# A change to a kernel

A Trainium2 kernel in Tile for eight cores. Each change is traced through the code before it is run; then its result is given, and at the end why.

## The inputs

From the reference program:

~~~python
kernel_name = 'mk_xattn_ffn_d1_seqx_r2_e29240'
~~~

The reference program's inputs, by name, type and shape, before any split over the cores:

~~~text
x: bfloat16 [16, 224, 512]
ctx_1024: bfloat16 [16, 750, 512]
L0_xattn_Wq: bfloat16 [512, 512]
L0_xattn_bq: bfloat16 [512]
L0_xattn_Wk: bfloat16 [512, 512]
L0_xattn_bk: bfloat16 [512]
L0_xattn_Wv: bfloat16 [512, 512]
L0_xattn_bv: bfloat16 [512]
L0_xattn_Wo: bfloat16 [512, 512]
L0_xattn_bo: bfloat16 [512]
L0_ffn_w_gate: bfloat16 [1408, 512]
L0_ffn_w_up: bfloat16 [1408, 512]
L0_ffn_w_down: bfloat16 [512, 1408]
~~~

## The kernel

This version passes the check below.

~~~python
import math
from contextlib import ExitStack
from concourse import bass, mybir
from concourse.masks import make_identity
from concourse.kernels.custom_comms.mesh import tile_mesh_allgather_device
BF = mybir.dt.bfloat16
F32 = mybir.dt.float32
I16 = mybir.dt.int16
I32 = mybir.dt.int32
A = mybir.AluOpType
AF = mybir.ActivationFunctionType
AX = mybir.AxisListType
NB, SQ, SK, D = 2, 224, 750, 512
TP = 112
KP = 125
NKT = 6
I = 1408
IH = 704
GROUPS = [list(range(8))]
SLOT = I + 6 * 128
LOOK = 3
SAFE = 2.0 ** 60
def input_shard_spec():
    all8 = ("core_a", "core_b", "hbm")
    quad = ("core_a", "core_b")
    return {
        "x": (all8, None, None),
        "ctx_1024": (all8, None, None),
        "L0_ffn_w_gate": ("hbm", quad),
        "L0_ffn_w_up": ("hbm", quad),
        "L0_ffn_w_down": (quad, "hbm"),
    }
def bcast(ap, n):
    return ap.unsqueeze(2).broadcast_to([ap.shape[0], ap.shape[1], n])
def kernel(tc, ins, outs):
    nc = tc.nc
    out = outs[0]
    PS = bass.MemoryType.PSUM
    with ExitStack() as stack:
        open_pool = lambda **k: stack.enter_context(tc.tile_pool(**k))
        cp = open_pool(name="const", bufs=1)
        wp = open_pool(name="work", bufs=2)
        psS = open_pool(name="pS", bufs=2, space=PS)
        psA = open_pool(name="pA", bufs=1, space=PS)
        psG = open_pool(name="pG", bufs=3, space=PS)
        early = ExitStack()
        ep = early.enter_context(tc.tile_pool(name="early", bufs=1))
        wnat = {}
        ctx = [ep.tile([KP, NKT, D], BF, name=f"ctx{b}") for b in range(NB)]
        xs = [cp.tile([TP, 2, D], BF, name=f"xin{b}") for b in range(NB)]
        def load_w(name, eng):
            t = ep.tile([128, 4, D], BF, name=f"nat_{name}")
            eng.dma_start(out=t[:], in_=ins[f"L0_xattn_{name}"][:, :].rearrange("(o p) c -> p o c", p=128))
            wnat[name] = t
        cview = [ins["ctx_1024"][b].rearrange("(t p) d -> p t d", p=KP) for b in range(NB)]
        xview = [ins["x"][b].rearrange("(t p) d -> p t d", p=TP) for b in range(NB)]
        for t in range(0, NKT, 2):
            nc.sync.dma_start(out=ctx[0][:, t:t + 2, :], in_=cview[0][:, t:t + 2, :])
        nc.scalar.dma_start(out=xs[0][:], in_=xview[0])
        load_w("Wk", nc.scalar)
        load_w("Wq", nc.sync)
        bias_nat = cp.tile([16, 128], BF, name="bias_nat")
        for i, n in enumerate(("bq", "bk", "bv", "bo")):
            nc.gpsimd.dma_start(
                out=bias_nat[4 * i:4 * i + 4, :], in_=ins[f"L0_xattn_{n}"].rearrange("(o p) -> o p", p=128)
            )
        bo_row = cp.tile([1, D], BF, name="bo_row")
        nc.gpsimd.dma_start(out=bo_row[:], in_=ins["L0_xattn_bo"].rearrange("(o p) -> o p", o=1))
        load_w("Wv", nc.sync)
        W = ep.tile([128, I + IH], BF, name="Wffn")
        wg, wu, wd = ins["L0_ffn_w_gate"], ins["L0_ffn_w_up"], ins["L0_ffn_w_down"]
        Wgu = W[:, 0:I].rearrange("p (t c) -> p t c", c=128)
        nc.sync.dma_start(out=Wgu[:, 0:5, :], in_=wg[0:640, :].rearrange("(t p) c -> p t c", p=128))
        nc.sync.dma_start(out=Wgu[0:64, 5, :], in_=wg[640:704, :])
        nc.sync.dma_start(out=Wgu[64:128, 5, :], in_=wu[0:64, :])
        nc.sync.dma_start(out=Wgu[:, 6:11, :], in_=wu[64:704, :].rearrange("(t p) c -> p t c", p=128))
        nc.sync.dma_start(out=W[:, I:I + IH], in_=wd[:, :])
        nc.sync.dma_start(out=ctx[1][:], in_=cview[1])
        nc.sync.dma_start(out=xs[1][:], in_=xview[1])
        load_w("Wo", nc.sync)
        ident = cp.tile([128, 128], BF, name="ident")
        make_identity(nc, ident[:])
        ones = cp.tile([128, 32], BF, name="ones")
        nc.vector.memset(ones[:], 1.0)
        ones_row = cp.tile([1, 128], BF, name="ones_row")
        nc.vector.memset(ones_row[:], 1.0)
        ones_f = cp.tile([128, 1], F32, name="ones_f")
        nc.vector.memset(ones_f[:], 1.0)
        mhalf = cp.tile([128, 2], F32, name="mhalf")
        nc.vector.memset(mhalf[:], -0.5)
        def evac(o, i, eng):
            if eng == "v":
                nc.vector.tensor_copy(o, i)
            else:
                nc.scalar.copy(o, i)
        WT = {}
        def transpose_w(name, pairs, eng):
            if name not in WT:
                WT[name] = cp.tile([128, 4, D], BF, name=f"T_{name}")
            t = WT[name]
            for o in pairs:
                ps = psG.tile([128, 4, 2, 128], BF, name="g")
                for o2 in range(2):
                    for c in range(4):
                        nc.tensor.transpose(ps[:, c, o2, :], wnat[name][:, o + o2, c * 128:(c + 1) * 128], ident[:])
                evac(t[:, :, o * 128:(o + 2) * 128], ps[:].rearrange("p c o k -> p c (o k)"), eng)
        ctxT = cp.tile([128, 4, NB * SK], BF, name="ctxT")
        def transpose_ctx(b, t, eng):
            ps = psG.tile([128, 4, 2, 128], BF, name="g")
            for t2 in range(2):
                for c in range(4):
                    nc.tensor.transpose(ps[:, c, t2, :KP], ctx[b][:, t + t2, c * 128:(c + 1) * 128], ident[:KP, :KP])
            evac(
                ctxT[:, :, b * SK + t * KP: b * SK + (t + 2) * KP].rearrange("p c (t k) -> p c t k", k=KP),
                ps[:, :, :, :KP], eng,
            )
        def layernorm(src, dst, n):
            st = wp.tile([TP, n, 6], F32, name="ln_st")
            mv = wp.tile([TP, n, 2], F32, name="ln_mv")
            rs = wp.tile([TP, n], F32, name="ln_rs")
            nm = wp.tile([TP, n], F32, name="ln_nm")
            for t in range(n):
                nc.vector.bn_stats(st[:, t, :], src(t))
                nc.vector.bn_aggr(mv[:, t, :], st[:, t, :])
            nc.vector.tensor_scalar(rs[:], mv[:, :, 1], 1e-5, None, A.add)
            nc.gpsimd.tensor_tensor(rs[:], rs[:], mhalf[:TP, :n], A.pow)
            nc.vector.scalar_tensor_tensor(nm[:], mv[:, :, 0], -1.0, rs[:], A.mult, A.mult)
            for t in range(n):
                nc.scalar.activation(dst(t), src(t), AF.Identity, bias=nm[:, t:t + 1], scale=rs[:, t:t + 1])
        QT = cp.tile([128, 4, NB * SQ], BF, name="QT")
        KT = cp.tile([128, 4, NB * SK], BF, name="KT")
        V = cp.tile([KP, NB * NKT, D], BF, name="V")
        biasT = cp.tile([128, 16], F32, name="biasT")
        xnT = {}
        def norm_x(b, eng):
            xn = wp.tile([TP, 2, D], BF, name="xn")
            layernorm(lambda t: xs[b][:, t, :], lambda t: xn[:, t, :], 2)
            ps = psG.tile([128, 4, 2, TP], BF, name="g")
            for t in range(2):
                for c in range(4):
                    nc.tensor.transpose(ps[:, c, t, :], xn[:, t, c * 128:(c + 1) * 128], ident[:TP, :TP])
            xnT[b] = wp.tile([128, 4, 2 * TP], BF, name="xnT")
            evac(xnT[b][:], ps[:].rearrange("p c t k -> p c (t k)"), eng)
        def biased(o, i, bias, eng):
            if eng == "a":
                nc.scalar.activation(o, i, AF.Identity, bias=bias)
            else:
                nc.vector.tensor_scalar(o, i, bias, None, A.add)
        def proj_q(b, os, eng):
            for o in os:
                pq = psG.tile([128, SQ], F32, name="g")
                for c in range(4):
                    nc.tensor.matmul(pq[:], WT["Wq"][:, c, o * 128:(o + 1) * 128], xnT[b][:, c, :], start=(c == 0), stop=(c == 3))
                biased(QT[:, o, b * SQ:(b + 1) * SQ], pq[:], biasT[:, o:o + 1], eng)
        def proj_k(b, o, eng):
            for n in range(2):
                s = b * SK + n * 375
                pk = psG.tile([128, 375], F32, name="g")
                for c in range(4):
                    nc.tensor.matmul(pk[:], WT["Wk"][:, c, o * 128:(o + 1) * 128], ctxT[:, c, s:s + 375], start=(c == 0), stop=(c == 3))
                biased(KT[:, o, s:s + 375], pk[:], biasT[:, 4 + o:5 + o], eng)
        def proj_v(b, t, eng):
            i = b * NKT + t
            pv = psG.tile([KP, D], F32, name="g")
            for c in range(4):
                nc.tensor.matmul(pv[:], ctxT[:, c, i * KP:(i + 1) * KP], WT["Wv"][:, c, :], start=(c == 0), stop=(c == 3))
            evac(V[:, i, :], pv[:], eng)
        nblk = (I + IH) // 16
        every = cp.tile([128, 8, SLOT], BF, name="every")
        w_am = ep.tile([128, nblk], F32, name="w_am")
        w_sc = ep.tile([128, nblk], F32, name="w_sc")
        w_rs = ep.tile([128, nblk], F32, name="w_rs")
        Wfq = ep.tile([128, I + IH], BF, name="W_q")
        Wb = W[:, :].rearrange("p (b k) -> p b k", k=16)
        def quant_weights(j):
            n3 = 44
            sl = slice(j * n3, (j + 1) * n3)
            am, sc, rs = w_am[:, sl], w_sc[:, sl], w_rs[:, sl]
            nc.vector.tensor_reduce(am, Wb[:, sl, :], AX.X, A.max, apply_absolute_value=True)
            nc.vector.tensor_scalar(sc, am, 1.0 / 6.0, 1e-12, A.mult, A.max)
            nc.vector.reciprocal(rs, sc)
            nc.vector.tensor_scalar(rs, rs, 1.0 - 2.0 ** -20, None, A.mult)
            v = ep.tile([128, n3, 16], F32, name="w_v")
            e = ep.tile([128, n3, 16], F32, name="w_e")
            nc.gpsimd.tensor_tensor(v[:], Wb[:, sl, :], bcast(rs, 16), A.mult)
            nc.vector.tensor_scalar(e[:].bitcast(I32), v[:].bitcast(I32), 0x7F800000, None, A.bitwise_and)
            nc.gpsimd.tensor_scalar(e[:], e[:], 1.0, 1.5 * 2.0 ** 22, A.max, A.mult)
            nc.gpsimd.tensor_tensor(v[:], v[:], e[:], A.add)
            nc.gpsimd.tensor_tensor(v[:], v[:], e[:], A.subtract)
            nc.gpsimd.tensor_tensor(
                Wfq[:, j * 704:(j + 1) * 704].rearrange("p (b k) -> p b k", k=16), v[:], bcast(sc, 16), A.mult
            )
        def share_weights():
            send = ep.tile([128, SLOT], BF, name="send")
            nc.gpsimd.memset(send[:, I + 5 * 128:], 0.0)
            for t0 in range(0, 16, 8):
                ps = psG.tile([128, 8, 128], BF, name="g")
                for t in range(8):
                    nc.tensor.transpose(ps[:, t, :], Wfq[:, (t0 + t) * 128:(t0 + t + 1) * 128], ident[:])
                evac(send[:, t0 * 128:(t0 + 8) * 128], ps[:].rearrange("p t k -> p (t k)"), "v")
            ps = psG.tile([64, 128], BF, name="g")
            nc.tensor.transpose(ps[:], Wfq[:, 2048:2112], ident[:])
            evac(send[0:64, 2048:2176], ps[:], "v")
            tile_mesh_allgather_device(tc, every[:], send[:], "R p f -> S p R f", replica_groups=GROUPS)
        OT = cp.tile([128, 4, NB * SQ], BF, name="OT")
        chk = cp.tile([128, 8], F32, name="chk")
        sscale = 1.0 / math.sqrt(32.0)
        units = [(b, o, kp) for b in range(NB) for o in range(4) for kp in range(3)]
        ptiles = {}
        avt = {}
        def emit_s(u):
            b, o, kp = units[u]
            ptiles[u] = []
            for pr in range(2):
                s = psS.tile([128, 2, D], F32, name="s")
                for kk in range(2):
                    kt = b * NKT + 2 * kp + kk
                    for j in range(2):
                        h = 2 * pr + j
                        nc.tensor.matmul(
                            s[:KP, j, kk * SQ:(kk + 1) * SQ],
                            KT[32 * h:32 * h + 32, o, kt * KP:(kt + 1) * KP],
                            QT[32 * h:32 * h + 32, o, b * SQ:(b + 1) * SQ],
                            start=True, stop=True,
                        )
                p = wp.tile([KP, 2, 2, SQ], BF, name="P", bufs=2 * LOOK + 3)
                nc.scalar.activation(
                    p[:].rearrange("p j k q -> p j (k q)"), s[:KP, :, 0:2 * SQ], AF.Exp, scale=sscale
                )
                ptiles[u].append(p)
        def emit_av(u):
            b, o, kp = units[u]
            if kp == 0:
                avt[b, o] = psA.tile([128, 2, SQ], F32, name="av")
            av = avt[b, o]
            P = ptiles.pop(u)
            for kk in range(2):
                kt = 2 * kp + kk
                for which in range(2):
                    for h in range(4):
                        col = (o * 4 + h) * 32
                        lhsT = V[:, b * NKT + kt, col:col + 32] if which == 0 else ones[:KP, :]
                        nc.tensor.matmul(
                            av[32 * h:32 * h + 32, which, :], lhsT, P[h // 2][:, h % 2, kk, :],
                            start=(kt == 0 and which == 0), stop=(kt == NKT - 1), skip_group_check=True,
                        )
            if kp == 2:
                rec = wp.tile([128, SQ], F32, name="rec")
                scr = wp.tile([128, SQ], F32, name="scr", bufs=1)
                nc.vector.reciprocal(rec[:], av[:, 1, :])
                nc.vector.tensor_tensor(OT[:, o, b * SQ:(b + 1) * SQ], av[:, 0, :], rec[:], A.mult)
                nc.vector.tensor_tensor_reduce(
                    scr[:], av[:, 1, :], rec[:], 1.0, 0.0, A.add, A.max, chk[:, 4 * b + o:4 * b + o + 1]
                )
        flag = cp.tile([1, 1], I32, name="flag")
        def emit_flag():
            good = wp.tile([128, 8], F32, name="good", bufs=1)
            gsum = wp.tile([128, 1], F32, name="gsum", bufs=1)
            nc.vector.tensor_scalar(good[:], chk[:], SAFE, None, A.is_lt)
            nc.vector.tensor_reduce(gsum[:], good[:], AX.X, A.add)
            pf = psG.tile([1, 1], F32, name="g")
            nc.tensor.matmul(pf[:], gsum[:], ones_f[:], start=True, stop=True)
            nc.vector.tensor_copy(flag[:], pf[:])
        def safe_attention(sp):
            for b in range(NB):
                with tc.For_i(0, 4, 1) as o:
                    kst = sp.tile([128, SK], BF, name="kst")
                    qst = sp.tile([128, SQ], BF, name="qst")
                    vst = sp.tile([KP, NKT, 128], BF, name="vst")
                    nc.vector.tensor_copy(kst[:], KT[:, bass.ds(o, 1), b * SK:(b + 1) * SK].rearrange("p a c -> p (a c)"))
                    nc.vector.tensor_copy(qst[:], QT[:, bass.ds(o, 1), b * SQ:(b + 1) * SQ].rearrange("p a c -> p (a c)"))
                    nc.vector.tensor_copy(vst[:], V[:, b * NKT:(b + 1) * NKT, bass.ds(o * 128, 128)])
                    po = psA.tile([128, SQ], F32, name="av")
                    for h in range(4):
                        r = slice(32 * h, 32 * h + 32)
                        for t in range(2):
                            s = psS.tile([TP, 2, D], F32, name="s")
                            for n in range(2):
                                nc.tensor.matmul(
                                    s[:, n, 0:375], qst[r, t * TP:(t + 1) * TP], kst[r, n * 375:(n + 1) * 375],
                                    start=True, stop=True,
                                )
                            mx = sp.tile([TP, 1], F32, name="mx")
                            nc.vector.tensor_reduce(mx[:], s[:, :, 0:375], AX.XY, A.max)
                            nc.vector.tensor_scalar(mx[:], mx[:], -sscale, None, A.mult)
                            p = sp.tile([TP, SK], BF, name="p")
                            sm = sp.tile([TP, 1], F32, name="sm")
                            nc.scalar.activation(
                                p[:].rearrange("p (n c) -> p n c", n=2), s[:, :, 0:375], AF.Exp,
                                bias=mx[:], scale=sscale, accum_out=sm[:],
                            )
                            nc.vector.reciprocal(sm[:], sm[:])
                            nc.vector.tensor_scalar(p[:], p[:], sm[:], None, A.mult)
                            pt = psG.tile([KP, NKT, 128], BF, name="g")
                            for k in range(NKT):
                                nc.tensor.transpose(pt[:, k, :TP], p[:, k * KP:(k + 1) * KP], ident[:TP, :TP])
                            pT = sp.tile([KP, NKT, TP], BF, name="pT")
                            nc.vector.tensor_copy(pT[:], pt[:, :, :TP])
                            for k in range(NKT):
                                nc.tensor.matmul(
                                    po[r, t * TP:(t + 1) * TP], vst[:, k, r], pT[:, k, :],
                                    start=(k == 0), stop=(k == NKT - 1), skip_group_check=True,
                                )
                    nc.vector.tensor_copy(OT[:, bass.ds(o, 1), b * SQ:(b + 1) * SQ].rearrange("p a c -> p (a c)"), po[:])
        cvec = cp.tile([TP, D], F32, name="cvec")
        def bias_const():
            pc = psG.tile([TP, D], F32, name="g")
            bvr = wp.tile([128, 4, TP], BF, name="bvr", bufs=1)
            nc.gpsimd.tensor_copy(bvr[:], bcast(biasT[:, 8:12], TP))
            for c in range(4):
                nc.tensor.matmul(pc[:], bvr[:, c, :], WT["Wo"][:, c, :], start=(c == 0), stop=False)
            nc.tensor.matmul(pc[:], ones_row[:, :TP], bo_row[:], start=False, stop=True)
            evac(cvec[:], pc[:], "v")
        def quant(src, dst, nb, q_on_pool=True):
            n = nb * 16
            v3 = lambda t: t.rearrange("p (b k) -> p b k", k=16)
            am = wp.tile([TP, nb], F32, name="q_am", bufs=3)
            sc = wp.tile([TP, nb], F32, name="q_sc", bufs=3)
            rs = wp.tile([TP, nb], F32, name="q_rs", bufs=3)
            v = wp.tile([TP, n], BF, name="q_v", bufs=3)
            e = wp.tile([TP, n], BF, name="q_e", bufs=3)
            nc.vector.tensor_reduce(am[:], v3(src), AX.X, A.max, apply_absolute_value=True)
            nc.vector.tensor_scalar(sc[:], am[:], 1.0 / 6.0, 1e-12, A.mult, A.max)
            nc.vector.reciprocal(rs[:], sc[:])
            nc.gpsimd.tensor_tensor(v3(v[:]), v3(src), bcast(rs[:], 16), A.mult)
            nc.vector.tensor_scalar(e[:].bitcast(I16), v[:].bitcast(I16), 0x7F80, None, A.bitwise_and)
            nc.vector.tensor_scalar(e[:], e[:], 1.0, 96.0, A.max, A.mult)
            nc.vector.tensor_tensor(v[:], v[:], e[:], A.add)
            nc.vector.tensor_tensor(v[:], v[:], e[:], A.subtract)
            eng = nc.gpsimd if q_on_pool else nc.vector
            eng.tensor_tensor(v3(dst), v3(v[:]), bcast(sc[:], 16), A.mult)
        x1 = cp.tile([TP, 4, D], F32, name="x1")
        xqT = cp.tile([128, 4, 4 * TP], BF, name="xqT")
        def wo_ln(b):
            xn2 = wp.tile([TP, 2, D], BF, name="xn")
            xq = wp.tile([TP, 2, D], BF, name="xq")
            for t in range(2):
                g = 2 * b + t
                nc.gpsimd.tensor_tensor(x1[:, g, :], xs[b][:, t, :], cvec[:], A.add)
                po = psG.tile([TP, D], F32, name="g")
                for c in range(4):
                    nc.tensor.matmul(po[:], OT[:, c, g * TP:(g + 1) * TP], WT["Wo"][:, c, :], start=(c == 0), stop=(c == 3))
                nc.vector.tensor_tensor(x1[:, g, :], po[:], x1[:, g, :], A.add)
            layernorm(lambda t: x1[:, 2 * b + t, :], lambda t: xn2[:, t, :], 2)
            for t in range(2):
                quant(xn2[:, t, :], xq[:, t, :], 32)
            ps = psG.tile([128, 4, 2, TP], BF, name="g")
            for t in range(2):
                for c in range(4):
                    nc.tensor.transpose(ps[:, c, t, :], xq[:, t, c * 128:(c + 1) * 128], ident[:TP, :TP])
            evac(xqT[:, :, b * SQ:(b + 1) * SQ], ps[:].rearrange("p c t k -> p c (t k)"), "v")
        def gate_up(g, fp):
            hqT = fp.tile([128, 2, 6, TP], BF, name="hqT", bufs=3)
            for hh in range(2):
                h = fp.tile([TP, IH], BF, name="h")
                hq = fp.tile([TP, IH], BF, name="hq")
                for sub in range(2):
                    pg = psG.tile([TP, 352], F32, name="g")
                    for c in range(4):
                        nc.tensor.matmul(pg[:], xqT[:, c, g * TP:(g + 1) * TP], every[:, 2 * c + hh, sub * 352:(sub + 1) * 352], start=(c == 0), stop=(c == 3))
                    sg = fp.tile([TP, 352], BF, name="sg")
                    nc.scalar.activation(sg[:], pg[:], AF.Silu)
                    pu = psG.tile([TP, 352], F32, name="g")
                    for c in range(4):
                        nc.tensor.matmul(pu[:], xqT[:, c, g * TP:(g + 1) * TP], every[:, 2 * c + hh, IH + sub * 352:IH + (sub + 1) * 352], start=(c == 0), stop=(c == 3))
                    nc.vector.tensor_tensor(h[:, sub * 352:(sub + 1) * 352], pu[:], sg[:], A.mult)
                quant(h[:], hq[:], 44)
                ps = psS.tile([128, 6, TP], BF, name="s")
                for j in range(6):
                    w = 128 if j < 5 else 64
                    nc.tensor.transpose(ps[:w, j, :], hq[:, j * 128:j * 128 + w], ident[:TP, :TP])
                evac(hqT[:, hh, 0:5, :], ps[:, 0:5, :], "a")
                evac(hqT[0:64, hh, 5, :], ps[0:64, 5, :], "a")
            return hqT
        def down(g, hqT, fp):
            pd = psA.tile([TP, D], F32, name="av")
            n = 0
            for hh in range(2):
                for j in range(6):
                    w = 128 if j < 5 else 64
                    rhs = every[:w, :, I + j * 128:I + (j + 1) * 128].rearrange("p (c two) k -> p c two k", two=2)[:, :, hh, :]
                    nc.tensor.matmul(pd[:], hqT[:w, hh, j, :], rhs, start=(n == 0), stop=(n == 11))
                    n += 1
            og = fp.tile([TP, D], BF, name="og", bufs=4)
            nc.vector.tensor_tensor(og[:], pd[:], x1[:, g, :], A.add)
            ga = fp.tile([TP, 8, D], BF, name="ga", bufs=2)
            tile_mesh_allgather_device(tc, ga[:], og[:], "R p f -> S p R f", replica_groups=GROUPS)
            b, t = divmod(g, 2)
            ov = out[:, :, :].rearrange("(r b) (t p) d -> b t p r d", b=2, p=TP)
            nc.sync.dma_start(out=ov[b, t], in_=ga[:])
        pb = psG.tile([128, 16], BF, name="g")
        nc.tensor.transpose(pb[:], bias_nat[:], ident[:16, :16])
        nc.vector.tensor_copy(biasT[:], pb[:])
        transpose_ctx(0, 0, "v")
        transpose_ctx(0, 2, "a")
        norm_x(0, "v")
        transpose_ctx(0, 4, "v")
        transpose_w("Wk", (0,), "a")
        proj_k(0, 0, "v")
        transpose_w("Wq", (0,), "a")
        proj_q(0, (0,), "v")
        emit_s(0)
        emit_s(1)
        emit_s(2)
        transpose_w("Wk", (2,), "v")
        transpose_w("Wq", (2,), "v")
        proj_q(0, (1, 2, 3), "v")
        transpose_w("Wv", (0, 2), "v")
        for t in range(NKT):
            proj_v(0, t, "v")
        proj_k(0, 1, "v")
        fill = {
            1: [lambda: quant_weights(0)],
            2: [lambda: proj_k(0, 2, "v")],
            3: [lambda: transpose_ctx(1, 0, "v"), lambda: quant_weights(1)],
            4: [lambda: transpose_ctx(1, 2, "v"), lambda: proj_k(0, 3, "v")],
            5: [lambda: transpose_ctx(1, 4, "v"), lambda: norm_x(1, "v"), lambda: quant_weights(2)],
            6: [lambda: proj_q(1, range(4), "v")],
            7: [lambda: proj_k(1, 0, "v"), share_weights],
            8: [lambda: proj_v(1, 0, "v"), lambda: proj_v(1, 1, "v")],
            9: [lambda: proj_v(1, 2, "v"), lambda: proj_v(1, 3, "v")],
            10: [lambda: proj_v(1, 4, "v"), lambda: proj_v(1, 5, "v"), lambda: proj_k(1, 1, "v")],
            12: [lambda: transpose_w("Wo", (0, 2), "v")],
            13: [lambda: proj_k(1, 2, "v")],
            14: [bias_const],
            16: [lambda: proj_k(1, 3, "v")],
            18: [lambda: wo_ln(0)],
        }
        for u in range(len(units)):
            if u + LOOK < len(units):
                emit_s(u + LOOK)
            emit_av(u)
            for f in fill.get(u, ()):
                f()
        emit_flag()
        early.close()
        fp = open_pool(name="ffn", bufs=2, reuse_waits="tile")
        ok = nc.values_load(
            flag[0:1, 0:1], min_val=0, max_val=1024,
            skip_runtime_bounds_check_because="the flag is a count of 1024 comparisons and only steers a branch",
        )
        with tc.If(ok < 1024):
            safe_attention(fp)
            wo_ln(0)
        h0 = gate_up(0, fp)
        wo_ln(1)
        h1 = gate_up(1, fp)
        down(0, h0, fp)
        h2 = gate_up(2, fp)
        down(1, h1, fp)
        h3 = gate_up(3, fp)
        down(2, h2, fp)
        down(3, h3, fp)
~~~

## The check

Each version is built for the chip and then run in the instruction-level simulator with its race detector on. The run must end, and the outputs must be finite and agree with the reference within bounds. A version can fail by a data race, a semaphore race, a deadlock, NaN or inf, wrong values, a read of memory that it has not written, or a refusal by the build. The simulator fills memory that was never written with NaN and refuses most reads of bytes that still belong to an earlier tile. Tile gives a tile its slot at its first write; tiles of one tag take their slots in the order in which the code first writes them, while other ready work may be reordered; a deadlock over slots is found when the kernel is built.

## Change 1, to the kernel above

~~~diff
--- before.py
+++ after.py
@@ -48,38 +48,44 @@
         wnat = {}
         ctx = [ep.tile([KP, NKT, D], BF, name=f"ctx{b}") for b in range(NB)]
         xs = [cp.tile([TP, 2, D], BF, name=f"xin{b}") for b in range(NB)]
-        def load_w(name, eng):
-            t = ep.tile([128, 4, D], BF, name=f"nat_{name}")
-            eng.dma_start(out=t[:], in_=ins[f"L0_xattn_{name}"][:, :].rearrange("(o p) c -> p o c", p=128))
-            wnat[name] = t
         cview = [ins["ctx_1024"][b].rearrange("(t p) d -> p t d", p=KP) for b in range(NB)]
         xview = [ins["x"][b].rearrange("(t p) d -> p t d", p=TP) for b in range(NB)]
-        for t in range(0, NKT, 2):
-            nc.sync.dma_start(out=ctx[0][:, t:t + 2, :], in_=cview[0][:, t:t + 2, :])
+        def load_w(name, eng, half):
+            if name not in wnat:
+                wnat[name] = ep.tile([128, 4, D], BF, name=f"nat_{name}")
+            o = slice(2 * half, 2 * half + 2)
+            src = ins[f"L0_xattn_{name}"][:, :].rearrange("(o p) c -> p o c", p=128)
+            eng.dma_start(out=wnat[name][:, o, :], in_=src[:, o, :])
         nc.scalar.dma_start(out=xs[0][:], in_=xview[0])
-        load_w("Wk", nc.scalar)
-        load_w("Wq", nc.sync)
+        nc.sync.dma_start(out=ctx[0][:, 0:2, :], in_=cview[0][:, 0:2, :])
+        nc.sync.dma_start(out=ctx[0][:, 2:4, :], in_=cview[0][:, 2:4, :])
+        load_w("Wk", nc.scalar, 0)
+        nc.sync.dma_start(out=ctx[0][:, 4:6, :], in_=cview[0][:, 4:6, :])
+        load_w("Wq", nc.sync, 0)
+        load_w("Wv", nc.sync, 0)
+        load_w("Wv", nc.sync, 1)
+        W = ep.tile([128, I + IH], BF, name="Wffn")
+        wg, wu, wd = ins["L0_ffn_w_gate"], ins["L0_ffn_w_up"], ins["L0_ffn_w_down"]
+        Wgu = W[:, 0:I].rearrange("p (t c) -> p t c", c=128)
+        nc.sync.dma_start(out=Wgu[:, 0:5, :], in_=wg[0:640, :].rearrange("(t p) c -> p t c", p=128))
+        nc.sync.dma_start(out=Wgu[0:64, 5, :], in_=wg[640:704, :])
+        nc.sync.dma_start(out=Wgu[64:128, 5, :], in_=wu[0:64, :])
+        load_w("Wk", nc.sync, 1)
+        load_w("Wq", nc.sync, 1)
+        nc.sync.dma_start(out=Wgu[:, 6:11, :], in_=wu[64:704, :].rearrange("(t p) c -> p t c", p=128))
+        nc.sync.dma_start(out=W[:, I:I + IH], in_=wd[:, :])
+        nc.sync.dma_start(out=ctx[1][:], in_=cview[1])
+        nc.sync.dma_start(out=xs[1][:], in_=xview[1])
+        load_w("Wo", nc.sync, 0)
+        load_w("Wo", nc.sync, 1)
+        ident = cp.tile([128, 128], BF, name="ident")
+        make_identity(nc, ident[:])
         bias_nat = cp.tile([16, 128], BF, name="bias_nat")
         for i, n in enumerate(("bq", "bk", "bv", "bo")):
             nc.gpsimd.dma_start(
                 out=bias_nat[4 * i:4 * i + 4, :], in_=ins[f"L0_xattn_{n}"].rearrange("(o p) -> o p", p=128)
             )
         bo_row = cp.tile([1, D], BF, name="bo_row")
-        nc.gpsimd.dma_start(out=bo_row[:], in_=ins["L0_xattn_bo"].rearrange("(o p) -> o p", o=1))
-        load_w("Wv", nc.sync)
-        W = ep.tile([128, I + IH], BF, name="Wffn")
-        wg, wu, wd = ins["L0_ffn_w_gate"], ins["L0_ffn_w_up"], ins["L0_ffn_w_down"]
-        Wgu = W[:, 0:I].rearrange("p (t c) -> p t c", c=128)
-        nc.sync.dma_start(out=Wgu[:, 0:5, :], in_=wg[0:640, :].rearrange("(t p) c -> p t c", p=128))
-        nc.sync.dma_start(out=Wgu[0:64, 5, :], in_=wg[640:704, :])
-        nc.sync.dma_start(out=Wgu[64:128, 5, :], in_=wu[0:64, :])
-        nc.sync.dma_start(out=Wgu[:, 6:11, :], in_=wu[64:704, :].rearrange("(t p) c -> p t c", p=128))
-        nc.sync.dma_start(out=W[:, I:I + IH], in_=wd[:, :])
-        nc.sync.dma_start(out=ctx[1][:], in_=cview[1])
-        nc.sync.dma_start(out=xs[1][:], in_=xview[1])
-        load_w("Wo", nc.sync)
-        ident = cp.tile([128, 128], BF, name="ident")
-        make_identity(nc, ident[:])
         ones = cp.tile([128, 32], BF, name="ones")
         nc.vector.memset(ones[:], 1.0)
         ones_row = cp.tile([1, 128], BF, name="ones_row")
@@ -121,9 +127,11 @@
             nm = wp.tile([TP, n], F32, name="ln_nm")
             for t in range(n):
                 nc.vector.bn_stats(st[:, t, :], src(t))
+            for t in range(n):
                 nc.vector.bn_aggr(mv[:, t, :], st[:, t, :])
             nc.vector.tensor_scalar(rs[:], mv[:, :, 1], 1e-5, None, A.add)
             nc.gpsimd.tensor_tensor(rs[:], rs[:], mhalf[:TP, :n], A.pow)
+            yield
             nc.vector.scalar_tensor_tensor(nm[:], mv[:, :, 0], -1.0, rs[:], A.mult, A.mult)
             for t in range(n):
                 nc.scalar.activation(dst(t), src(t), AF.Identity, bias=nm[:, t:t + 1], scale=rs[:, t:t + 1])
@@ -134,7 +142,8 @@
         xnT = {}
         def norm_x(b, eng):
             xn = wp.tile([TP, 2, D], BF, name="xn")
-            layernorm(lambda t: xs[b][:, t, :], lambda t: xn[:, t, :], 2)
+            yield from layernorm(lambda t: xs[b][:, t, :], lambda t: xn[:, t, :], 2)
+            yield
             ps = psG.tile([128, 4, 2, TP], BF, name="g")
             for t in range(2):
                 for c in range(4):
@@ -180,11 +189,11 @@
             nc.vector.tensor_scalar(sc, am, 1.0 / 6.0, 1e-12, A.mult, A.max)
             nc.vector.reciprocal(rs, sc)
             nc.vector.tensor_scalar(rs, rs, 1.0 - 2.0 ** -20, None, A.mult)
-            v = ep.tile([128, n3, 16], F32, name="w_v")
-            e = ep.tile([128, n3, 16], F32, name="w_e")
-            nc.gpsimd.tensor_tensor(v[:], Wb[:, sl, :], bcast(rs, 16), A.mult)
+            v = ep.tile([128, n3, 16], F32, name="w_v", bufs=2)
+            e = ep.tile([128, n3, 16], F32, name="w_e", bufs=2)
+            nc.vector.tensor_tensor(v[:], Wb[:, sl, :], bcast(rs, 16), A.mult)
             nc.vector.tensor_scalar(e[:].bitcast(I32), v[:].bitcast(I32), 0x7F800000, None, A.bitwise_and)
-            nc.gpsimd.tensor_scalar(e[:], e[:], 1.0, 1.5 * 2.0 ** 22, A.max, A.mult)
+            nc.vector.tensor_scalar(e[:], e[:], 1.0, 1.5 * 2.0 ** 22, A.max, A.mult)
             nc.gpsimd.tensor_tensor(v[:], v[:], e[:], A.add)
             nc.gpsimd.tensor_tensor(v[:], v[:], e[:], A.subtract)
             nc.gpsimd.tensor_tensor(
@@ -252,202 +261,263 @@
                 nc.vector.tensor_tensor_reduce(
                     scr[:], av[:, 1, :], rec[:], 1.0, 0.0, A.add, A.max, chk[:, 4 * b + o:4 * b + o + 1]
                 )
-        flag = cp.tile([1, 1], I32, name="flag")
-        def emit_flag():
-            good = wp.tile([128, 8], F32, name="good", bufs=1)
+        flags = [cp.tile([1, 1], I32, name=f"flag{b}") for b in range(NB)]
+        def emit_flag(b):
+            good = wp.tile([128, 4], F32, name="good", bufs=1)
             gsum = wp.tile([128, 1], F32, name="gsum", bufs=1)
-            nc.vector.tensor_scalar(good[:], chk[:], SAFE, None, A.is_lt)
+            nc.vector.tensor_scalar(good[:], chk[:, 4 * b:4 * b + 4], SAFE, None, A.is_lt)
             nc.vector.tensor_reduce(gsum[:], good[:], AX.X, A.add)
             pf = psG.tile([1, 1], F32, name="g")
             nc.tensor.matmul(pf[:], gsum[:], ones_f[:], start=True, stop=True)
-            nc.vector.tensor_copy(flag[:], pf[:])
-        def safe_attention(sp):
-            for b in range(NB):
-                with tc.For_i(0, 4, 1) as o:
-                    kst = sp.tile([128, SK], BF, name="kst")
-                    qst = sp.tile([128, SQ], BF, name="qst")
-                    vst = sp.tile([KP, NKT, 128], BF, name="vst")
-                    nc.vector.tensor_copy(kst[:], KT[:, bass.ds(o, 1), b * SK:(b + 1) * SK].rearrange("p a c -> p (a c)"))
-                    nc.vector.tensor_copy(qst[:], QT[:, bass.ds(o, 1), b * SQ:(b + 1) * SQ].rearrange("p a c -> p (a c)"))
-                    nc.vector.tensor_copy(vst[:], V[:, b * NKT:(b + 1) * NKT, bass.ds(o * 128, 128)])
-                    po = psA.tile([128, SQ], F32, name="av")
-                    for h in range(4):
-                        r = slice(32 * h, 32 * h + 32)
-                        for t in range(2):
-                            s = psS.tile([TP, 2, D], F32, name="s")
-                            for n in range(2):
-                                nc.tensor.matmul(
-                                    s[:, n, 0:375], qst[r, t * TP:(t + 1) * TP], kst[r, n * 375:(n + 1) * 375],
-                                    start=True, stop=True,
-                                )
-                            mx = sp.tile([TP, 1], F32, name="mx")
-                            nc.vector.tensor_reduce(mx[:], s[:, :, 0:375], AX.XY, A.max)
-                            nc.vector.tensor_scalar(mx[:], mx[:], -sscale, None, A.mult)
-                            p = sp.tile([TP, SK], BF, name="p")
-                            sm = sp.tile([TP, 1], F32, name="sm")
-                            nc.scalar.activation(
-                                p[:].rearrange("p (n c) -> p n c", n=2), s[:, :, 0:375], AF.Exp,
-                                bias=mx[:], scale=sscale, accum_out=sm[:],
-                            )
-                            nc.vector.reciprocal(sm[:], sm[:])
-                            nc.vector.tensor_scalar(p[:], p[:], sm[:], None, A.mult)
-                            pt = psG.tile([KP, NKT, 128], BF, name="g")
-                            for k in range(NKT):
-                                nc.tensor.transpose(pt[:, k, :TP], p[:, k * KP:(k + 1) * KP], ident[:TP, :TP])
-                            pT = sp.tile([KP, NKT, TP], BF, name="pT")
-                            nc.vector.tensor_copy(pT[:], pt[:, :, :TP])
-                            for k in range(NKT):
-                                nc.tensor.matmul(
-                                    po[r, t * TP:(t + 1) * TP], vst[:, k, r], pT[:, k, :],
-                                    start=(k == 0), stop=(k == NKT - 1), skip_group_check=True,
-                                )
-                    nc.vector.tensor_copy(OT[:, bass.ds(o, 1), b * SQ:(b + 1) * SQ].rearrange("p a c -> p (a c)"), po[:])
+            nc.vector.tensor_copy(flags[b][:], pf[:])
+        def guard(b, sp):
+            ok = nc.values_load(
+                flags[b][0:1, 0:1], min_val=0, max_val=512,
+                skip_runtime_bounds_check_because="the flag is a count of 512 comparisons and only steers a branch",
+            )
+            with tc.If(ok < 512):
+                safe_attention(b, sp)
+        def safe_attention(b, sp):
+            with tc.For_i(0, 4, 1) as o, tc.For_i(0, 2, 1) as t:
+                kst = sp.tile([128, SK], BF, name="kst", bufs=1)
+                qst = sp.tile([128, TP], BF, name="qst", bufs=1)
+                vst = sp.tile([KP, NKT, 128], BF, name="vst", bufs=1)
+                nc.vector.tensor_copy(kst[:], KT[:, bass.ds(o, 1), b * SK:(b + 1) * SK].rearrange("p a c -> p (a c)"))
+                nc.vector.tensor_copy(
+                    qst[:], QT[:, bass.ds(o, 1), bass.ds(b * SQ + t * TP, TP)].rearrange("p a c -> p (a c)")
+                )
+                nc.vector.tensor_copy(vst[:], V[:, b * NKT:(b + 1) * NKT, bass.ds(o * 128, 128)])
+                po = psA.tile([128, TP], F32, name="av")
+                for h in range(4):
+                    r = slice(32 * h, 32 * h + 32)
+                    s = psS.tile([TP, 2, D], F32, name="s")
+                    for n in range(2):
+                        nc.tensor.matmul(s[:, n, 0:375], qst[r, :], kst[r, n * 375:(n + 1) * 375], start=True, stop=True)
+                    mx = sp.tile([TP, 1], F32, name="mx", bufs=1)
+                    nc.vector.tensor_reduce(mx[:], s[:, :, 0:375], AX.XY, A.max)
+                    nc.vector.tensor_scalar(mx[:], mx[:], -sscale, None, A.mult)
+                    p = sp.tile([TP, SK], BF, name="p", bufs=1)
+                    sm = sp.tile([TP, 1], F32, name="sm", bufs=1)
+                    nc.scalar.activation(
+                        p[:].rearrange("p (n c) -> p n c", n=2), s[:, :, 0:375], AF.Exp,
+                        bias=mx[:], scale=sscale, accum_out=sm[:],
+                    )
+                    nc.vector.reciprocal(sm[:], sm[:])
+                    nc.vector.tensor_scalar(p[:], p[:], sm[:], None, A.mult)
+                    pt = psG.tile([KP, NKT, 128], BF, name="g")
+                    for k in range(NKT):
+                        nc.tensor.transpose(pt[:, k, :TP], p[:, k * KP:(k + 1) * KP], ident[:TP, :TP])
+                    pT = sp.tile([KP, NKT, TP], BF, name="pT", bufs=1)
+                    nc.vector.tensor_copy(pT[:], pt[:, :, :TP])
+                    for k in range(NKT):
+                        nc.tensor.matmul(
+                            po[r, :], vst[:, k, r], pT[:, k, :],
+                            start=(k == 0), stop=(k == NKT - 1), skip_group_check=True,
+                        )
+                nc.vector.tensor_copy(
+                    OT[:, bass.ds(o, 1), bass.ds(b * SQ + t * TP, TP)].rearrange("p a c -> p (a c)"), po[:]
+                )
         cvec = cp.tile([TP, D], F32, name="cvec")
         def bias_const():
             pc = psG.tile([TP, D], F32, name="g")
             bvr = wp.tile([128, 4, TP], BF, name="bvr", bufs=1)
+            nc.gpsimd.dma_start(out=bo_row[:], in_=ins["L0_xattn_bo"].rearrange("(o p) -> o p", o=1))
             nc.gpsimd.tensor_copy(bvr[:], bcast(biasT[:, 8:12], TP))
             for c in range(4):
                 nc.tensor.matmul(pc[:], bvr[:, c, :], WT["Wo"][:, c, :], start=(c == 0), stop=False)
             nc.tensor.matmul(pc[:], ones_row[:, :TP], bo_row[:], start=False, stop=True)
             evac(cvec[:], pc[:], "v")
-        def quant(src, dst, nb, q_on_pool=True):
+        pools = {}
+        def quant(src, dst, nb, pool=True):
             n = nb * 16
             v3 = lambda t: t.rearrange("p (b k) -> p b k", k=16)
-            am = wp.tile([TP, nb], F32, name="q_am", bufs=3)
-            sc = wp.tile([TP, nb], F32, name="q_sc", bufs=3)
-            rs = wp.tile([TP, nb], F32, name="q_rs", bufs=3)
-            v = wp.tile([TP, n], BF, name="q_v", bufs=3)
-            e = wp.tile([TP, n], BF, name="q_e", bufs=3)
+            eng = nc.gpsimd if pool else nc.vector
+            am = pools["ffn"].tile([TP, nb], F32, name="q_am", bufs=5)
+            sc = pools["ffn"].tile([TP, nb], F32, name="q_sc", bufs=5)
+            rs = pools["ffn"].tile([TP, nb], F32, name="q_rs", bufs=5)
+            v = pools["ffn"].tile([TP, n], BF, name="q_v", bufs=5)
+            e = pools["ffn"].tile([TP, n], BF, name="q_e", bufs=5)
             nc.vector.tensor_reduce(am[:], v3(src), AX.X, A.max, apply_absolute_value=True)
             nc.vector.tensor_scalar(sc[:], am[:], 1.0 / 6.0, 1e-12, A.mult, A.max)
             nc.vector.reciprocal(rs[:], sc[:])
-            nc.gpsimd.tensor_tensor(v3(v[:]), v3(src), bcast(rs[:], 16), A.mult)
+            eng.tensor_tensor(v3(v[:]), v3(src), bcast(rs[:], 16), A.mult)
+            yield
             nc.vector.tensor_scalar(e[:].bitcast(I16), v[:].bitcast(I16), 0x7F80, None, A.bitwise_and)
             nc.vector.tensor_scalar(e[:], e[:], 1.0, 96.0, A.max, A.mult)
             nc.vector.tensor_tensor(v[:], v[:], e[:], A.add)
             nc.vector.tensor_tensor(v[:], v[:], e[:], A.subtract)
-            eng = nc.gpsimd if q_on_pool else nc.vector
             eng.tensor_tensor(v3(dst), v3(v[:]), bcast(sc[:], 16), A.mult)
+        def both(*gens):
+            live = list(gens)
+            while live:
+                for g in list(live):
+                    if next(g, "end") == "end":
+                        live.remove(g)
+                if live:
+                    yield
         x1 = cp.tile([TP, 4, D], F32, name="x1")
         xqT = cp.tile([128, 4, 4 * TP], BF, name="xqT")
+        def x_bias(b):
+            for t in range(2):
+                nc.gpsimd.tensor_tensor(x1[:, 2 * b + t, :], xs[b][:, t, :], cvec[:], A.add)
         def wo_ln(b):
             xn2 = wp.tile([TP, 2, D], BF, name="xn")
             xq = wp.tile([TP, 2, D], BF, name="xq")
             for t in range(2):
                 g = 2 * b + t
-                nc.gpsimd.tensor_tensor(x1[:, g, :], xs[b][:, t, :], cvec[:], A.add)
                 po = psG.tile([TP, D], F32, name="g")
                 for c in range(4):
                     nc.tensor.matmul(po[:], OT[:, c, g * TP:(g + 1) * TP], WT["Wo"][:, c, :], start=(c == 0), stop=(c == 3))
                 nc.vector.tensor_tensor(x1[:, g, :], po[:], x1[:, g, :], A.add)
-            layernorm(lambda t: x1[:, 2 * b + t, :], lambda t: xn2[:, t, :], 2)
-            for t in range(2):
-                quant(xn2[:, t, :], xq[:, t, :], 32)
+            yield from layernorm(lambda t: x1[:, 2 * b + t, :], lambda t: xn2[:, t, :], 2)
+            yield
+            yield from both(*[quant(xn2[:, t, :], xq[:, t, :], 32) for t in range(2)])
+            yield
             ps = psG.tile([128, 4, 2, TP], BF, name="g")
             for t in range(2):
                 for c in range(4):
                     nc.tensor.transpose(ps[:, c, t, :], xq[:, t, c * 128:(c + 1) * 128], ident[:TP, :TP])
             evac(xqT[:, :, b * SQ:(b + 1) * SQ], ps[:].rearrange("p c t k -> p c (t k)"), "v")
-        def gate_up(g, fp):
-            hqT = fp.tile([128, 2, 6, TP], BF, name="hqT", bufs=3)
-            for hh in range(2):
-                h = fp.tile([TP, IH], BF, name="h")
-                hq = fp.tile([TP, IH], BF, name="hq")
-                for sub in range(2):
-                    pg = psG.tile([TP, 352], F32, name="g")
-                    for c in range(4):
-                        nc.tensor.matmul(pg[:], xqT[:, c, g * TP:(g + 1) * TP], every[:, 2 * c + hh, sub * 352:(sub + 1) * 352], start=(c == 0), stop=(c == 3))
-                    sg = fp.tile([TP, 352], BF, name="sg")
-                    nc.scalar.activation(sg[:], pg[:], AF.Silu)
-                    pu = psG.tile([TP, 352], F32, name="g")
-                    for c in range(4):
-                        nc.tensor.matmul(pu[:], xqT[:, c, g * TP:(g + 1) * TP], every[:, 2 * c + hh, IH + sub * 352:IH + (sub + 1) * 352], start=(c == 0), stop=(c == 3))
-                    nc.vector.tensor_tensor(h[:, sub * 352:(sub + 1) * 352], pu[:], sg[:], A.mult)
-                quant(h[:], hq[:], 44)
-                ps = psS.tile([128, 6, TP], BF, name="s")
-                for j in range(6):
-                    w = 128 if j < 5 else 64
-                    nc.tensor.transpose(ps[:w, j, :], hq[:, j * 128:j * 128 + w], ident[:TP, :TP])
-                evac(hqT[:, hh, 0:5, :], ps[:, 0:5, :], "a")
-                evac(hqT[0:64, hh, 5, :], ps[0:64, 5, :], "a")
-            return hqT
-        def down(g, hqT, fp):
+        hqT = {}
+        def gate_up(g, hh, fp, pool=True):
+            if hh == 0:
+                hqT[g] = fp.tile([128, 2, 6, TP], BF, name="hqT", bufs=3)
+            h = fp.tile([TP, IH], BF, name="h", bufs=3)
+            hq = fp.tile([TP, IH], BF, name="hq", bufs=3)
+            sg = fp.tile([TP, 2, 352], BF, name="sg")
+            acc = []
+            for base in (0, IH):
+                pg = psS.tile([TP, 2, D], F32, name="s")
+                for c in range(4):
+                    for sub in range(2):
+                        nc.tensor.matmul(
+                            pg[:, sub, 0:352], xqT[:, c, g * TP:(g + 1) * TP],
+                            every[:, 2 * c + hh, base + sub * 352:base + (sub + 1) * 352],
+                            start=(c == 0), stop=(c == 3),
+                        )
+                if base == 0:
+                    nc.scalar.activation(sg[:], pg[:, :, 0:352], AF.Silu)
+                else:
+                    nc.vector.tensor_tensor(h[:].rearrange("p (s c) -> p s c", s=2), pg[:, :, 0:352], sg[:], A.mult)
+            yield from quant(h[:], hq[:], 44, pool)
+            yield
+            ps = psG.tile([128, 6, TP], BF, name="g")
+            for j in range(6):
+                w = 128 if j < 5 else 64
+                nc.tensor.transpose(ps[:w, j, :], hq[:, j * 128:j * 128 + w], ident[:TP, :TP])
+            evac(hqT[g][:, hh, 0:5, :], ps[:, 0:5, :], "a")
+            evac(hqT[g][0:64, hh, 5, :], ps[0:64, 5, :], "a")
+        def down(g, fp):
             pd = psA.tile([TP, D], F32, name="av")
             n = 0
             for hh in range(2):
                 for j in range(6):
                     w = 128 if j < 5 else 64
                     rhs = every[:w, :, I + j * 128:I + (j + 1) * 128].rearrange("p (c two) k -> p c two k", two=2)[:, :, hh, :]
-                    nc.tensor.matmul(pd[:], hqT[:w, hh, j, :], rhs, start=(n == 0), stop=(n == 11))
+                    nc.tensor.matmul(pd[:], hqT[g][:w, hh, j, :], rhs, start=(n == 0), stop=(n == 11))
                     n += 1
-            og = fp.tile([TP, D], BF, name="og", bufs=4)
+            og = fp.tile([TP, D], BF, name="og")
             nc.vector.tensor_tensor(og[:], pd[:], x1[:, g, :], A.add)
-            ga = fp.tile([TP, 8, D], BF, name="ga", bufs=2)
+            ga = fp.tile([TP, 8, D], BF, name="ga")
             tile_mesh_allgather_device(tc, ga[:], og[:], "R p f -> S p R f", replica_groups=GROUPS)
             b, t = divmod(g, 2)
             ov = out[:, :, :].rearrange("(r b) (t p) d -> b t p r d", b=2, p=TP)
             nc.sync.dma_start(out=ov[b, t], in_=ga[:])
+        stack.enter_context(tc.manual_schedule())
+        step = lambda g: next(g, None)
+        n0 = norm_x(0, "v")
+        step(n0)
         pb = psG.tile([128, 16], BF, name="g")
         nc.tensor.transpose(pb[:], bias_nat[:], ident[:16, :16])
+        transpose_ctx(0, 0, "v")
+        step(n0)
         nc.vector.tensor_copy(biasT[:], pb[:])
-        transpose_ctx(0, 0, "v")
         transpose_ctx(0, 2, "a")
-        norm_x(0, "v")
+        step(n0)
         transpose_ctx(0, 4, "v")
         transpose_w("Wk", (0,), "a")
+        transpose_w("Wq", (0,), "v")
         proj_k(0, 0, "v")
-        transpose_w("Wq", (0,), "a")
-        proj_q(0, (0,), "v")
+        proj_q(0, (0,), "a")
         emit_s(0)
+        transpose_w("Wv", (0,), "v")
         emit_s(1)
+        transpose_w("Wv", (2,), "v")
+        proj_v(0, 0, "v")
         emit_s(2)
-        transpose_w("Wk", (2,), "v")
-        transpose_w("Wq", (2,), "v")
-        proj_q(0, (1, 2, 3), "v")
-        transpose_w("Wv", (0, 2), "v")
-        for t in range(NKT):
-            proj_v(0, t, "v")
+        proj_v(0, 1, "v")
         proj_k(0, 1, "v")
+        proj_q(0, (1,), "v")
+        n1 = norm_x(1, "v")
+        w0 = wo_ln(0)
         fill = {
-            1: [lambda: quant_weights(0)],
-            2: [lambda: proj_k(0, 2, "v")],
-            3: [lambda: transpose_ctx(1, 0, "v"), lambda: quant_weights(1)],
-            4: [lambda: transpose_ctx(1, 2, "v"), lambda: proj_k(0, 3, "v")],
-            5: [lambda: transpose_ctx(1, 4, "v"), lambda: norm_x(1, "v"), lambda: quant_weights(2)],
-            6: [lambda: proj_q(1, range(4), "v")],
-            7: [lambda: proj_k(1, 0, "v"), share_weights],
+            0: [lambda: proj_v(0, 2, "v"), lambda: proj_v(0, 3, "v")],
+            1: [lambda: proj_v(0, 4, "v"), lambda: proj_v(0, 5, "v"), lambda: quant_weights(0)],
+            2: [lambda: transpose_w("Wk", (2,), "v"), lambda: transpose_w("Wq", (2,), "v"),
+                lambda: proj_k(0, 2, "v"), lambda: proj_q(0, (2,), "v")],
+            3: [lambda: proj_q(0, (3,), "v"), lambda: transpose_ctx(1, 0, "v"), lambda: quant_weights(1)],
+            4: [lambda: proj_k(0, 3, "v"), lambda: transpose_ctx(1, 2, "v"), lambda: step(n1)],
+            5: [lambda: transpose_ctx(1, 4, "v"), lambda: step(n1), lambda: quant_weights(2)],
+            6: [lambda: step(n1), lambda: proj_q(1, range(2), "v")],
+            7: [lambda: proj_q(1, range(2, 4), "v"), lambda: proj_k(1, 0, "v")],
             8: [lambda: proj_v(1, 0, "v"), lambda: proj_v(1, 1, "v")],
-            9: [lambda: proj_v(1, 2, "v"), lambda: proj_v(1, 3, "v")],
-            10: [lambda: proj_v(1, 4, "v"), lambda: proj_v(1, 5, "v"), lambda: proj_k(1, 1, "v")],
-            12: [lambda: transpose_w("Wo", (0, 2), "v")],
-            13: [lambda: proj_k(1, 2, "v")],
-            14: [bias_const],
-            16: [lambda: proj_k(1, 3, "v")],
-            18: [lambda: wo_ln(0)],
+            9: [lambda: proj_v(1, 2, "v"), share_weights],
+            10: [lambda: proj_v(1, 3, "v"), lambda: proj_v(1, 4, "v")],
+            11: [lambda: proj_v(1, 5, "v"), lambda: proj_k(1, 1, "v")],
+            12: [lambda: transpose_w("Wo", (0, 2), "v"), lambda: emit_flag(0)],
+            13: [bias_const, lambda: x_bias(0), lambda: x_bias(1)],
+            14: [lambda: proj_k(1, 2, "v")],
+            15: [lambda: step(w0)],
+            16: [lambda: proj_k(1, 3, "v"), lambda: step(w0)],
+            18: [lambda: step(w0)],
+            19: [lambda: step(w0)],
+            21: [lambda: step(w0)],
         }
+        fp = None
         for u in range(len(units)):
             if u + LOOK < len(units):
                 emit_s(u + LOOK)
             emit_av(u)
             for f in fill.get(u, ()):
                 f()
-        emit_flag()
-        early.close()
-        fp = open_pool(name="ffn", bufs=2, reuse_waits="tile")
-        ok = nc.values_load(
-            flag[0:1, 0:1], min_val=0, max_val=1024,
-            skip_runtime_bounds_check_because="the flag is a count of 1024 comparisons and only steers a branch",
-        )
-        with tc.If(ok < 1024):
-            safe_attention(fp)
-            wo_ln(0)
-        h0 = gate_up(0, fp)
-        wo_ln(1)
-        h1 = gate_up(1, fp)
-        down(0, h0, fp)
-        h2 = gate_up(2, fp)
-        down(1, h1, fp)
-        h3 = gate_up(3, fp)
-        down(2, h2, fp)
-        down(3, h3, fp)
+            if u == 14:
+                early.close()
+                fp = pools["ffn"] = open_pool(name="ffn", bufs=2, reuse_waits="tile")
+                guard(0, fp)
+        gu = {(g, hh): gate_up(g, hh, fp, pool=(g < 3)) for g in range(4) for hh in range(2)}
+        step(gu[0, 0])
+        emit_flag(1)
+        step(gu[0, 1])
+        step(gu[0, 0])
+        guard(1, fp)
+        w1 = wo_ln(1)
+        step(w1)
+        step(gu[0, 1])
+        step(w1)
+        step(gu[1, 0])
+        step(gu[0, 0])
+        step(w1)
+        step(gu[1, 1])
+        step(gu[0, 1])
+        step(w1)
+        step(gu[1, 0])
+        down(0, fp)
+        step(w1)
+        step(gu[1, 1])
+        step(gu[2, 0])
+        step(gu[1, 0])
+        step(gu[2, 1])
+        step(gu[1, 1])
+        step(gu[2, 0])
+        down(1, fp)
+        step(gu[3, 0])
+        step(gu[2, 1])
+        step(gu[2, 0])
+        step(gu[3, 1])
+        step(gu[3, 0])
+        step(gu[2, 1])
+        down(2, fp)
+        step(gu[3, 1])
+        step(gu[3, 0])
+        step(gu[3, 1])
+        down(3, fp)
~~~

### Trace

1. Hunks in order.
   - Loads: `load_w` takes a half (`wnat[name][:, o, :]`, 2 of 4 blocks). The queue order changes, the bias loads move behind `make_identity`, and the `bo_row` load moves into `bias_const`.
   - `layernorm`, `norm_x`, `quant`, `wo_ln` and `gate_up` become generators with `yield`.
   - `quant_weights`: tags `w_v`, `w_e` get bufs=2; the multiply and the max/mult move to VectorE.
   - `flag` becomes `flags[b]`, limit 512; `guard(b, sp)` wraps `safe_attention(b, sp)`, now two nested loops.
   - `quant` tags move to the ffn pool with bufs=5; `x_bias` is split off `wo_ln`.
   - `gate_up`: accumulators move to tag "s" (2 banks each), transposes to "g"; h and hq get 3 slots, og 2.
   - `manual_schedule`, a new `fill`, and the early pool closed at u == 14.

2. Loads. Are all halves written before they are read? Half 0 covers blocks 0:2 and half 1 blocks 2:4. Wk, Wq, Wv and Wo each get both calls. `transpose_w("Wk", (0,))` reads blocks 0 and 1 only; the later `(2,)` reads 2 and 3. The W pieces cover 0:5, both halves of 5, 6:11 and the 704 down columns, as before. `bo_row` is written by `nc.gpsimd.dma_start(out=bo_row[:]...` ahead of the only matmul that reads it.

3. Generator trips. `layernorm` yields once and `norm_x` once more, so three steps are needed. `n0` gets three before `proj_q(0, (0,), "a")`; `n1` gets steps at u=4, 5, 6, the third just before `proj_q(1, range(2), "v")`, so `xnT[1]` exists. `wo_ln`: layernorm (1), after it (2), `both` (3), after `both` (4), the end (5). In `both`, the first pass gets None from each quant and yields; the second gets "end" from each, empties `live` and does not yield. `w0` has steps at 15, 16, 18, 19, 21: five. `w1` also has five before `step(gu[2, 0])`, which reads xqT columns of batch 1. Each `gate_up` has two yields and needs three steps; counting the tail gives three for each of the eight, with both thirds of g before `down(g, fp)`. No unfinished generator remains.

4. Attention operands, in written order.
   - `emit_s(3)` at u=0 is (0,1,0): K and Q of o=1 are in the prelude, and `(0,)` of Wk/Wq covers o=0, 1.
   - `emit_s(6)` at u=3 needs o=2: K and Q in fill 2, after the `(2,)` transposes.
   - `emit_s(9)` at u=6 needs o=3: Q at 3, K at 4.
   - `emit_s(12)` at u=9: Q at 6 and 7, K at 7, ctxT of batch 1 at 3, 4, 5.
   - `emit_s(15)`, `(18)`, `(21)` at 12, 15, 18: K at 11, 14, 16.
   - V: `emit_av(0)` uses tiles 0, 1 (prelude), u=1 uses 2, 3 (fill 0), u=2 uses 4, 5 (fill 1). Batch 1: u=12 uses fill 8, u=13 uses fills 9 and 10, u=14 uses 10 and 11.

   Every read follows its writer in the text.

5. Could a fixed order deadlock on slots?
   - "P" has 9: six in the prelude, eight after `emit_s(3)`, and `emit_av(0)` then frees two.
   - "g" has 3: `pb` stays open over one `transpose_ctx`, which closes itself; the other uses evacuate at once.
   - "av" has 1: u=14 is (1,0,2), so its kp==2 reads are written before `guard(0, fp)` takes "av", and the next is u=15. `guard(1)` and each `down` come after the previous evacuation.
   - "s" in `gate_up` holds two; Silu and the multiply free them inside the step.
   - Quant tags have 5: at the busiest point gu[1,0], the two of w1 and gu[1,1] are live, four in all.
   - hqT has 3: hqT[3] is first written at the third step of gu[3,0], after `down(0, fp)`.
   - hq is live for at most two calls at once: in the tail gu[2,1] and gu[3,0] overlap, gu[2,0] having been read before.
   - `w_v` with 2 slots and three calls waits on a finished first call.

6. Early pool closed at u == 14. What still reads it? Wo is transposed at 12, `share_weights` with `send` ran at 9, the ctx transposes ended at 5, `quant_weights` at 5. `proj_k(1, 3)` at 16 reads WT and ctxT, both in `cp`. The first quant in the ffn pool is step three of `w0` at u=18, after `pools["ffn"]` is set. Overlay waits are Tile's, with the same `reuse_waits="tile"`.

7. Space. cp: 114528 B with every (34816), WT (16384), V, KT and ctxT. wp without the quant tags is about 31700. ffn: quant 16720, hqT 8064, h and hq 8448, sg 2816, og 2048, ga 16384, safe path about 6170, together 60650. The sum is about 206900 of about 212800 usable (the Trainium skill, SBUF, puts about 208 KiB after the scratch); padding adds under 1 KiB. The early phase is about 54300 in place of the 60650. PSUM: 2x2 + 1 + 3 = 8 banks. It fits, with a margin slightly above 5 KiB.

8. Operands. `pg[:, sub, 0:352]` puts sub 0 and 1 in separate 2 KiB banks, since D fp32 is 2048 B. The interleaved groups with `start=(c == 0)` therefore do not clear one another's bits; the Trainium skill, PSUM, confines such a clear to one bank. `ps` of [128,6,112] bf16 is 1344 B, one bank. GpSimd reads only SBUF, `xs`, `cvec`, `h` and `xn2` among it. In `quant_weights` VectorE does the same fp32 arithmetic. `v` and `e` stay fp32.

9. Guards. `emit_flag(0)` at 12 reads chk 0:4, completed at u=11; 4 x 128 = 512 agrees with `ok < 512`. `guard(0)` stands before the first `w0` step, so any repaired OT is what `wo_ln(0)` reads; `emit_flag(1)` follows unit 23 and `guard(1)` precedes `w1`. The loop writes OT at `bass.ds(b * SQ + t * TP, TP)`, at most 336 + 112 = 448, the row's end. po[r, :] has one group per quadrant. `x_bias` fills x1 once at 13, after `bias_const`, and `wo_ln` adds once per row group, so no double addition arises.

10. Collectives. All cores run the same order and none sits inside an If, so a core that takes a branch only arrives later. The internals of the mesh helper and of `manual_schedule` are not printed.

11. No fault was found. The riskiest new access is the ffn pool laid over the early pool mid-loop with `guard(0, fp)` taking "av"; it is closed by u=14 being kp == 2 and by `share_weights` and the Wo transpose standing earlier. The remaining doubt is the fixed order against unseen helper waits, and the space margin. The forecast is that the version will pass.

Verdict before the run: it passes the check (chance of passing: 82 in 100).

### Result

The version passed the check.

## Why change 1 passed

A near version deadlocked:

~~~text
concourse.bass_interp.DeadlockException: Deadlock detected!
Tile q_sc_1998 (needed by I-2003, InstTensorScalarPtr from kernel.py::340) is waiting for a slot of tag 'q_sc' (without tag= or offset=, a tile's tag is its name) of pool 'work' (bufs=3); all of that tag's slots are held by q_sc_1939, q_sc_1957, q_sc_1966.
If the tiles on a line above must be live at the same time, raise bufs= for their tag or give some of them another tag.
Core 0, ins I-2004, InstReciprocal from kernel.py::341 deadlocked waiting for instruction I-2003, InstTensorScalarPtr from kernel.py::340 to complete in instruction I-2004
[cut]
~~~

From that version to this one:

~~~diff
--- before.py
+++ after.py
@@ -328,13 +328,14 @@
             nc.tensor.matmul(pc[:], ones_row[:, :TP], bo_row[:], start=False, stop=True)
             evac(cvec[:], pc[:], "v")
+        pools = {}
         def quant(src, dst, nb, pool=True):
             n = nb * 16
             v3 = lambda t: t.rearrange("p (b k) -> p b k", k=16)
             eng = nc.gpsimd if pool else nc.vector
-            am = wp.tile([TP, nb], F32, name="q_am", bufs=3)
-            sc = wp.tile([TP, nb], F32, name="q_sc", bufs=3)
-            rs = wp.tile([TP, nb], F32, name="q_rs", bufs=3)
-            v = wp.tile([TP, n], BF, name="q_v", bufs=3)
-            e = wp.tile([TP, n], BF, name="q_e", bufs=3)
+            am = pools["ffn"].tile([TP, nb], F32, name="q_am", bufs=5)
+            sc = pools["ffn"].tile([TP, nb], F32, name="q_sc", bufs=5)
+            rs = pools["ffn"].tile([TP, nb], F32, name="q_rs", bufs=5)
+            v = pools["ffn"].tile([TP, n], BF, name="q_v", bufs=5)
+            e = pools["ffn"].tile([TP, n], BF, name="q_e", bufs=5)
             nc.vector.tensor_reduce(am[:], v3(src), AX.X, A.max, apply_absolute_value=True)
             nc.vector.tensor_scalar(sc[:], am[:], 1.0 / 6.0, 1e-12, A.mult, A.max)
@@ -482,5 +483,5 @@
             if u == 14:
                 early.close()
-                fp = open_pool(name="ffn", bufs=2, reuse_waits="tile")
+                fp = pools["ffn"] = open_pool(name="ffn", bufs=2, reuse_waits="tile")
                 guard(0, fp)
         gu = {(g, hh): gate_up(g, hh, fp, pool=(g < 3)) for g in range(4) for hh in range(2)}
~~~

The place that could break is the `q_sc` tag of `quant`. The new `yield` after `eng.tensor_tensor(v3(v[:]), v3(src), bcast(rs[:], 16), A.mult)` leaves `sc` live until the last line, `eng.tensor_tensor(v3(dst), v3(v[:]), bcast(sc[:], 16), A.mult)`.

By the steps in the code, `step(gu[1, 0])` opens one such tile, the third `step(w1)` opens two through `both`, and `step(gu[1, 1])` needs a fourth. The first to close are the two of `w1`, at its fourth step, written later.

The near version had `bufs=3`. Its message shows q_sc_1998, needed by I-2003, waiting while q_sc_1939, q_sc_1957 and q_sc_1966 hold every slot; by the count above these are `gu[1, 0]` and the two of `w1`, the only calls still open at that point. I-2003 is a VectorE `tensor_scalar`. The holders' last reads of `sc` are on GpSimd, and the VectorE lines that feed those reads stand behind it in the written order that `manual_schedule` presumably keeps.

`bufs=5` in `pools["ffn"]` covers the peak of four. `v` lives as long as `sc` and has five slots too.

The rule, from the message, is that a tag needs as many slots as tiles that must be live together. In the starting kernel `quant` had no `yield`, so each call wrote its own last read before the next call, and three slots sufficed.

On a chip. No chip run of this version is shown, and a pass in the simulator leaves that open.

The trace in hindsight. The forecast was right. Step 5 decided it: "gu[1,0], the two of w1 and gu[1,1] are live, four in all", against five slots. The near version's message fits that count, with three held and a fourth waiting.

Step 7 is false in "cp: 114528 B": the printed tiles add to 114548 B, since `ones_f` (4), `mhalf` (8) and the two flags (8) are missing. Its total of about 206900 B and its fit below about 212800 B stand.

The pass settles the doubts of step 11 about space and, for the simulator only, about the fixed order against the helper's waits. Step 10 left the mesh helper and `manual_schedule` open as not printed, and step 6 left the overlay waits to Tile.

To carry over. When a helper becomes a generator whose steps are interleaved in a fixed order, count for each tag the tiles still awaiting their last read across the `yield` at the busiest step, and compare that with `bufs`.
